# A change to a kernel

A Trainium2 kernel in raw Bass. Each change is traced through the code before it is run; then its result is given, and at the end why.

## The inputs

From the reference program:

~~~python
kernel_name = 'mk_metaformer_d1_conv_nchw128_r4_de9199'
_drawn_inputs = setup_inputs
def setup_inputs(seed: int=0):
    np.random.seed(seed)
    _w = jnp.asarray
    def _rec_inputs():
        import jax
        import jax.numpy as jnp
        _gk = jax.random.key(seed)
        x = -7.109e-05 + 0.9999 * jax.random.normal(jax.random.fold_in(_gk, 1), (8, 32, 64, 64), jnp.float32)
        return x
    x = _rec_inputs()
    def _L0_conv_setup():
        import jax, jax.numpy as jnp
        import numpy as np
        HEADS = 4
        DIM_HEAD = 32
        LN_EPS = 1e-05
        key = jax.random.key(seed)
        k1, k2, k3 = jax.random.split(key, 3)
        B, C, T, F = (8, 32, 64, 64)
        hidden = HEADS * DIM_HEAD
        x = jax.random.normal(k1, (B, C, T, F), dtype=jnp.float32)
        w_qkv = jax.random.normal(k2, (hidden * 3, C), dtype=jnp.float32) * (1.0 / np.sqrt(C))
        b_qkv = jnp.zeros((hidden * 3,), dtype=jnp.float32)
        w_out = jax.random.normal(k3, (C, hidden), dtype=jnp.float32) * (1.0 / np.sqrt(hidden))
        b_out = jnp.zeros((C,), dtype=jnp.float32)
        g_ln = jnp.ones((C,), dtype=jnp.float32)
        return {'x': x, 'w_qkv': w_qkv, 'b_qkv': b_qkv, 'w_out': w_out, 'b_out': b_out, 'g_ln': g_ln}
    _L0_conv_all = _L0_conv_setup()
    _L0_conv_in = {k: v for k, v in _L0_conv_all.items() if k in ('w_qkv', 'b_qkv', 'w_out', 'b_out', 'g_ln')}
    del _L0_conv_all
    def _L0_ffn_setup():
        import jax, jax.numpy as jnp
        import numpy as np
        B, N, D, C, E, K = (8, 2048, 32, 32, 8, 2)
        key = jax.random.key(seed)
        k0, k1, k2 = jax.random.split(key, 3)
        x = jax.random.normal(k0, (B, N, D), dtype=jnp.float32)
        router_w = jax.random.normal(k1, (D, E), dtype=jnp.float32) * 0.05
        router_b = jnp.zeros((E,), dtype=jnp.float32)
        expert_w = jax.random.normal(k2, (E, D, C), dtype=jnp.float32) * (1.0 / np.sqrt(D))
        expert_b = jnp.zeros((E, C), dtype=jnp.float32)
        return {'x': x, 'router_w': router_w, 'router_b': router_b, 'expert_w': expert_w, 'expert_b': expert_b}
    _L0_ffn_all = _L0_ffn_setup()
    _L0_ffn_in = {k: v for k, v in _L0_ffn_all.items() if k in ('router_w', 'router_b', 'expert_w', 'expert_b')}
    del _L0_ffn_all
    return {'x': x, 'L0_conv_w_qkv': _L0_conv_in['w_qkv'], 'L0_conv_b_qkv': _L0_conv_in['b_qkv'], 'L0_conv_w_out': _L0_conv_in['w_out'], 'L0_conv_b_out': _L0_conv_in['b_out'], 'L0_conv_g_ln': _L0_conv_in['g_ln'], 'L0_ffn_router_w': _L0_ffn_in['router_w'], 'L0_ffn_router_b': _L0_ffn_in['router_b'], 'L0_ffn_expert_w': _L0_ffn_in['expert_w'], 'L0_ffn_expert_b': _L0_ffn_in['expert_b']}
def setup_inputs(seed=0):
    import zlib
    import numpy as np
    out = dict(_drawn_inputs(seed))
    spreads = {'L0_conv_b_qkv': (0.0, 2.0),
     'L0_conv_b_out': (0.0, 0.1),
     'L0_conv_g_ln': (1.0, 0.2),
     'L0_ffn_router_b': (0.0, 0.1),
     'L0_ffn_expert_b': (0.0, 0.1)}
    factors = {'L0_conv_w_qkv': 8.0, 'L0_conv_w_out': 8.0}
    for name, (base, spread) in spreads.items():
        noise = np.random.default_rng([zlib.crc32(name.encode()), seed]).standard_normal(out[name].shape)
        drawn = base * np.exp(spread * noise) if base else spread * noise
        out[name] = jnp.asarray(drawn.astype(out[name].dtype))
    for name, factor in factors.items():
        out[name] = (out[name] * factor).astype(out[name].dtype)
    return out
~~~

## The kernel

This version passes the check below. Parts that the changes do not touch are left out, as marked.

~~~python
import concourse.bass as bass
from concourse import mybir
from contextlib import ExitStack
NB, C, N = 8, 32, 4096
HEADS, DH = 4, 32
CH = HEADS * DH
P = 128
G = N // P
J = P // C
T = G // J
E = 8
EPS = 1e-5
EPS_IN = 1e-6
SCALE = DH ** -0.5
QMAX, NORM, KMAX, GATE = 4, 8, 4, 8
QEXP, XT, STACK, KEXP, OUTU = 8, 2, 4, 8, 2
LAST = 26
STEPS = range(LAST)
AT_QEXP = (0, 1, 2, 3, 4, 5, 6, 7)
AT_ATTEND = (2, 3, 4, 5, 6, 7, 8, 9)
AT_HEADS = (3, 5, 7, 9)
AT_SQUARE2 = 10
AT_X2 = 13
AT_CENTER3 = 16
AT_SCALE3 = 21
AT_RSTD2 = (11, 12, 12, 13)
AT_MEAN3 = 15
AT_SQUARE3 = 18
AT_RSTD3 = (18, 19, 19, 20)
AT_SPLIT3 = 22
AT_STACK3 = (0, 1, 2, 3)
AT_ROUTER = 4
AT_ROUTE = (4, 5, 5, 6, 6, 7)
AT_RESIDUAL = 5
AT_E2 = 6
AT_GATES = 7
AT_EXPERTS = (8, 9, 10, 11, 12, 14, 15, 17)
AT_OUT = (9, 10, 11, 12, 13, 15, 16, 18)
AT_XT = (18, 19)
AT_MEAN1 = 20
AT_CENTER1 = 20
AT_SQUARE1 = 21
AT_RSTD1 = (22, 23, 23, 24)
AT_SCALE1 = 0
AT_SPLIT1 = 2
AT_STACK1 = (8, 9, 10, 11)
AT_KMAX = (9, 10, 11, 12)
AT_KROW = 13
AT_KROW_TURN = 14
AT_KROW_ADD = 15
AT_QMAX = (12, 13, 14, 15)
AT_QROWS_TURN = (15, 17)
AT_QROWS_COPY = (16, 18)
AT_KEXP = (16,17,18,19,20,20,21,21)
AT_SUMS = (17,18,19,20,21,22,22,23)
AT_CONTEXT = (23,24,25)
AT_CONTEXT_TURN = (24,25)
EKS = 4
GATEDS = 4
SETUP_V = 34
def build(nc, x, w_qkv, b_qkv, w_out, b_out, g_ln, router_w, router_b, expert_w, expert_b, out):
    f32, f16, u32, i32 = mybir.dt.float32, mybir.dt.float16, mybir.dt.uint32, mybir.dt.int32
    ALU, ACT, AX = mybir.AluOpType, mybir.ActivationFunctionType, mybir.AxisListType
    x_v = x.rearrange("b c (j t) f -> b j c (t f)", j=J)
    out_v = out.rearrange("b c (j t) f -> b j c (t f)", j=J)
    ctx = ExitStack()
    with ctx:
        def sb(name, shape, dt=f32):
            return ctx.enter_context(nc.sbuf_tensor(name, shape, dt))
        def sem(name):
            return ctx.enter_context(nc.semaphore(name))
        ident = sb("ident", [P, P])
        ident16 = sb("ident16", [P, P], f16)
        ones = sb("ones", [P, P])
        headmask = sb("headmask", [P, HEADS, C])
        ctxscale = sb("ctxscale", [P, HEADS, C])
        ctxbias = sb("ctxbias", [P, HEADS, C])
        bout_rep = sb("bout_rep", [P, C])
        bout_mean = sb("bout_mean", [P, 1])
        bout_centered = sb("bout_centered", [P, C])
        g_rep = sb("g_rep", [P, C])
        u_mean = sb("u_mean", [C + 1, HEADS])
        maxpick = sb("maxpick", [P, 16, CH], f16)
        rank = sb("rank", [P, G, E])
        row_high = sb("row_high", [P, 1])
        row_low = sb("row_low", [P, 1])
        w_nat = sb("w_nat", [P, 3, C])
        b_nat = sb("b_nat", [P, 3])
        qk_nat = sb("qk_nat", [P, 2, P])
        v_nat = sb("v_nat", [P, C + 1])
        wo_nat = sb("wo_nat", [C, P])
        wo_block = sb("wo_block", [P, HEADS, C])
        u_mat = sb("u_mat", [C + 1, P])
        NW = 2 * CH + E * C + E
        w_rows = sb("w_rows", [P, NW])
        w_high = sb("w_high", [P, NW], f16)
        w_low = sb("w_low", [P, NW], f16)
        w_stack = sb("w_stack", [P, NW], f16)
        groups = [(0, 2 * CH), (2 * CH, 2 * CH + E * C), (2 * CH + E * C, NW)]
        amax = sb("amax", [P, 3])
        gmax = sb("gmax", [3, 1])
        gpow = sb("gpow", [3, 1])
        gdiag = sb("gdiag", [3, 3])
        wscale = sb("wscale", [P, 3])
        winv = sb("winv", [P, 3])
        ws_q = w_stack[:, 0:CH]
        ws_k = w_stack[:, CH:2 * CH]
        ws_e = w_stack[:, 2 * CH:2 * CH + E * C]
        ws_r = w_stack[:, 2 * CH + E * C:NW]
        x_in = sb("x_in", [P, N // J])
        x_tok = sb("x_tok", [P, 2, G * C])
        LN = (1, 2, 3)
        centered = {k: sb(f"centered{k}", [P, G * C]) for k in LN}
        squares = {k: sb(f"squares{k}", [P, G * C]) for k in LN}
        nsum = {k: sb(f"nsum{k}", [P, G]) for k in LN}
        nmean = {k: sb(f"nmean{k}", [P, G]) for k in LN}
        vsum = {k: sb(f"vsum{k}", [P, G]) for k in LN}
        vari = {k: sb(f"vari{k}", [P, G]) for k in LN}
        root = {k: sb(f"root{k}", [P, G]) for k in LN}
        rr = {k: sb(f"rr{k}", [P, G]) for k in LN}
        ru = {k: sb(f"ru{k}", [P, G]) for k in LN}
        rstd = {k: sb(f"rstd{k}", [P, G]) for k in LN}
        xhat = sb("xhat", [P, G, C + 1])
        xhat3 = sb("xhat3", [P, G, C])
        parts = {k: sb(f"parts{k}", [P, G, P], f16) for k in (1, 3)}
        stack = {k: sb(f"stack{k}", [P, N], f16) for k in (1, 3)}
        kmax = sb("kmax", [P, KMAX])
        nkmax = sb("nkmax", [P, 1])
        kmax_nat = sb("kmax_nat", [P, P], f16)
        ws_kmax = sb("ws_kmax", [P, CH], f16)
        ek = sb("ek", [P, EKS, 4, CH])
        gnat = sb("gnat", [P, P])
        grec = sb("grec", [P, 1])
        gtr = sb("gtr", [C + 1, P])
        mix = sb("mix", [P, P])
        mixz = sb("mixz", [P, P + HEADS])
        nqmax = sb("nqmax", [P, 2, 16 * HEADS])
        qmax_nat = sb("qmax_nat", [P, 2, 2, 16 * HEADS], f16)
        qmax_tr = sb("qmax_tr", [P, 2, P], f16)
        eq = sb("eq", [P, EKS, 4 * P])
        zrec = sb("zrec", [P, 2, 4, HEADS])
        heads = sb("heads", [P, G, CH])
        pairs = sb("pairs", [P, G, 2 * C])
        scaled = sb("scaled", [P, G * C])
        gained = sb("gained", [P, G * C])
        x2 = sb("x2", [P, G * C])
        residual = sb("residual", [P, G * C])
        logit = sb("logit", [P, G, E])
        logit2 = sb("logit2", [P, G, E])
        tie1 = sb("tie1", [P, G, E])
        tie2 = sb("tie2", [P, G, E])
        one1 = sb("one1", [P, G, E])
        one2 = sb("one2", [P, G, E])
        gates = sb("gates", [P, G, E])
        top1 = sb("top1", [P, G])
        top2 = sb("top2", [P, G])
        pick1 = sb("pick1", [P, G])
        pick2 = sb("pick2", [P, G])
        gap = sb("gap", [P, G])
        e2 = sb("e2", [P, G])
        den = sb("den", [P, G])
        g1 = sb("g1", [P, G])
        g2 = sb("g2", [P, G])
        gated = sb("gated", [P, GATEDS, E, 4, C])
        y_out = sb("y_out", [P, N // J])
        wide = ctx.enter_context(nc.psum_tensor("wide", [P, 2, 1024], f32))
        narrow = ctx.enter_context(nc.psum_tensor("narrow", [P, 2, 512], f32))
        sums = ctx.enter_context(nc.psum_tensor("sums", [P, 512], f32))
        small = ctx.enter_context(nc.psum_tensor("small", [P, 512], f32))
        loaded = sem("weights_loaded")
        made = sem("constants_made")
        setup_v = sem("setup_vector_steps")
        setup_t = sem("setup_tensor_steps")
        x_loaded = sem("x_loaded")
        stored = sem("stored")
        wide_full, wide_free = sem("wide_full"), sem("wide_free")
        narrow_full, narrow_free = sem("narrow_full"), sem("narrow_free")
        small_full, small_free = sem("small_full"), sem("small_free")
        mean_ready = {k: sem(f"mean_ready{k}") for k in (1, 3)}
        center_ready = {k: sem(f"center_ready{k}") for k in LN}
        square_ready = {k: sem(f"square_ready{k}") for k in LN}
        rstd_ready = {k: sem(f"rstd_ready{k}") for k in LN}
        xhat_ready = {k: sem(f"xhat_ready{k}") for k in LN}
        high_ready = {k: sem(f"high_ready{k}") for k in (1, 3)}
        parts_ready = {k: sem(f"parts_ready{k}") for k in (1, 3)}
        kmax_nat_ready = sem("kmax_nat_ready")
        ek_used = sem("ek_used")
        mixz_ready = sem("mixz_ready")
        qmax_nat_ready = sem("qmax_nat_ready")
        x2_ready = sem("x2_ready")
        residual_ready = sem("residual_ready")
        gap_ready, e2_ready = sem("gap_ready"), sem("e2_ready")
        probs_ready, gates_ready = sem("probs_ready"), sem("gates_ready")
        gated_used = sem("gated_used")
        out_full = sem("out_full")
        y_ready = sem("y_ready")
        y_free = sem("y_free")
        ln1_v, kq_v = sem("layernorm1_vector_steps"), sem("key_query_vector_steps")
        norm_v = sem("normalise_vector_steps")
        ln23_v, route_v = sem("layernorm23_vector_steps"), sem("route_vector_steps")
        heads_p, ln2_p, gates_p = sem("heads_pool_steps"), sem("layernorm2_pool_steps"), sem("gates_pool_steps")
        LN1_V, KQ_V, LN23_V, ROUTE_V = 10, 5, 19, 14
        class Chain:
            def __init__(self, eng, s, base):
                self.eng, self.s, self.base, self.n = eng, s, base, 0
            def inc(self, ins):
                ins.then_inc(self.s, 1)
                self.n += 1
                return self
            def wait(self):
                self.eng.wait_ge(self.s, self.base + self.n)
        class Places:
            def __init__(self, i, cur, prev, nxt, ahead):
                if isinstance(i, int):
                    a, b, c, d = (min(max(i + k, 0), NB) for k in (2, 1, 0, -1))
                    self.w, self.n, self.s = 8 * b + 8 * c + 8 * d, 2 * a + 12 * b + 8 * c + 4 * d, 6 * b + d
                else:
                    self.w, self.n, self.s = 24 * i, 26 * i + 12, 7 * i + 5
                w = n = s = 0
                self.qexp, self.norm, self.gate, self.kmax, self.qmax = {}, {}, {}, {}, {}
                self.xt, self.kexp, self.stack = {}, {}, {1: {}, 3: {}}
                if prev:
                    self.logit, s = s, s + 1
                if nxt:
                    self.ktr, self.qtr, self.ctx, self.gtr, self.mix = s, s + 1, s + 3, s + 4, s + 5
                for step in STEPS:
                    for there, table, at in ((ahead, self.xt, AT_XT), (prev, self.stack[3], AT_STACK3),
                                             (cur, self.qexp, AT_QEXP), (nxt, self.stack[1], AT_STACK1),
                                             (nxt, self.kexp, AT_KEXP)):
                        for unit, its_step in enumerate(at):
                            if there and its_step == step:
                                table[unit], n = n, n + 1
                    for there, table, at in ((cur, self.norm, AT_ATTEND), (prev, self.gate, AT_EXPERTS),
                                             (nxt, self.kmax, AT_KMAX), (nxt, self.qmax, AT_QMAX)):
                        for unit, its_step in enumerate(at):
                            if there and its_step == step:
                                table[unit], w = w, w + 1
        def run(engine, iteration):
            iteration(-2, False, False, False, True)
            iteration(-1, False, False, True, True)
            iteration(0, True, False, True, True)
            with engine.Fori(1, NB - 2) as i:
                iteration(i, True, True, True, True)
            iteration(NB - 2, True, True, True, False)
            iteration(NB - 1, True, True, False, False)
            iteration(NB, False, True, False, False)
        def units(there, at, step):
            return [unit for unit, its_step in enumerate(at) if there and its_step == step]
        def wait_slot(eng, free, at, slots):
            if isinstance(at, int) and at < slots:
                return
            eng.wait_ge(free, at - slots + 1)
        block = ctx.enter_context(nc.Block())
        @block.sync
        def _(sp):
            def load(b):
                sp.dma_start(x_in[:, :], x_v[bass.ds(b, 1)].rearrange("b j c i -> (b j) c i")).then_inc(x_loaded, 16)
            load(0)
            sp.dma_start(w_nat[:, :, :], w_qkv.rearrange("(s p) c -> p s c", p=P)).then_inc(loaded, 16)
            sp.dma_start(b_nat[:, :], b_qkv.rearrange("(s p) -> p s", p=P),
                         allow_slow_non_contiguous=True).then_inc(loaded, 16)
            sp.dma_start(wo_nat[:, :], w_out).then_inc(loaded, 16)
            sp.dma_start(bout_rep[:, :], b_out.partition_broadcast(P)).then_inc(loaded, 16)
            sp.dma_start(g_rep[:, :], g_ln.partition_broadcast(P)).then_inc(loaded, 16)
            sp.wait_ge(made, 1)
            lo, hi = groups[1]
            for r in range(3):
                rows = slice(C * r, C * r + C)
                sp.dma_start(w_rows[rows, lo:hi].rearrange("d (e c) -> d e c", e=E),
                             expert_w.rearrange("e d c -> d e c")).then_inc(loaded, 16)
                sp.dma_start(w_rows[rows, hi:NW], router_w).then_inc(loaded, 16)
            for r in (96, 97):
                sp.dma_start(w_rows[r:r + 1, lo:hi],
                             expert_b.rearrange("e c -> (e c)").unsqueeze(0)).then_inc(loaded, 16)
                sp.dma_start(w_rows[r:r + 1, hi:NW], router_b.unsqueeze(0)).then_inc(loaded, 16)
            def store(b):
                sp.wait_ge(y_ready, OUTU * b + OUTU)
                sp.dma_start(out_v[bass.ds(b, 1)].rearrange("b j c i -> (b j) c i"), y_out[:, :]).then_inc(stored, 16)
                sp.wait_ge(stored, 16 * b + 16)
                sp.sem_inc(y_free, 1)
            def load_next(b):
                sp.wait_ge(mean_ready[1], b)
                load(b)
            sp.sem_inc(y_free, 1)
            load_next(1)
            load_next(2)
            with sp.Fori(1, NB - 2) as i:
                load_next(i + 2)
                store(i - 1)
            for b in range(NB - 3, NB):
                store(b)
        @block.gpsimd
        def _(pool):
            nc.gpsimd.memset(w_rows[:], 0.0).then_inc(made, 1)
            nc.gpsimd.memset(ones[:], 1.0).then_inc(made, 1)
            nc.gpsimd.memset(maxpick[:], 0.0).then_inc(made, 1)
            nc.gpsimd.memset(qk_nat[:], 0.0).then_inc(made, 1)
            nc.gpsimd.memset(kmax_nat[:], 0.0).then_inc(made, 1)
            nc.gpsimd.memset(gnat[:], 0.0).then_inc(made, 1)
            nc.gpsimd.memset(xhat[:, :, C:C + 1], 1.0).then_inc(made, 1)
            for k in (1, 3):
                nc.gpsimd.memset(parts[k][:, :, 96:P], 1.0).then_inc(made, 1)
            pool.wait_ge(made, 9)
            nc.gpsimd.affine_select(out=ident[:], in_=ones[:], pattern=[[-1, P]], compare_op=ALU.is_equal,
                                    fill=0.0, base=0, channel_multiplier=1).then_inc(made, 1)
            nc.gpsimd.affine_select(out=ident16[:], in_=ones[:], pattern=[[-1, P]], compare_op=ALU.is_equal,
                                    fill=0.0, base=0, channel_multiplier=1).then_inc(made, 1)
            nc.gpsimd.affine_select(out=headmask[:], in_=ones[:].rearrange("p (h c) -> p h c", h=HEADS),
                                    pattern=[[-DH, HEADS], [0, C]], compare_op=ALU.is_ge,
                                    fill=0.0, base=0, channel_multiplier=1).then_inc(made, 1)
            nc.gpsimd.affine_select(out=maxpick[:].rearrange("p t (h d) -> p t h d", h=HEADS),
                                    in_=maxpick[:].rearrange("p t (h d) -> p t h d", h=HEADS),
                                    pattern=[[-HEADS, 16], [-1, HEADS], [0, DH]], compare_op=ALU.not_equal,
                                    fill=1.0, base=0, channel_multiplier=1).then_inc(made, 1)
            nc.gpsimd.affine_select(out=row_high[:], in_=ones[:, 0:1], pattern=[[0, 1]], compare_op=ALU.is_ge,
                                    fill=0.0, base=63, channel_multiplier=-1).then_inc(made, 1)
            nc.gpsimd.affine_select(out=row_low[:], in_=ones[:, 0:1], pattern=[[0, 1]], compare_op=ALU.is_ge,
                                    fill=0.0, base=-64, channel_multiplier=1).then_inc(made, 1)
            pool.wait_ge(made, 15)
            nc.gpsimd.affine_select(out=headmask[:], in_=headmask[:], pattern=[[DH, HEADS], [0, C]],
                                    compare_op=ALU.is_ge, fill=0.0, base=DH - 1,
                                    channel_multiplier=-1).then_inc(made, 1)
            nc.gpsimd.affine_select(out=maxpick[:].rearrange("p t (h d) -> p t h d", h=HEADS),
                                    in_=maxpick[:].rearrange("p t (h d) -> p t h d", h=HEADS),
                                    pattern=[[-HEADS, 16], [-1, HEADS], [0, DH]], compare_op=ALU.not_equal,
                                    fill=1.0, base=-64, channel_multiplier=1).then_inc(made, 1)
            nc.gpsimd.affine_select(out=row_high[:], in_=row_high[:], pattern=[[0, 1]], compare_op=ALU.not_equal,
                                    fill=1.0, base=-96, channel_multiplier=1).then_inc(made, 1)
            nc.gpsimd.affine_select(out=row_low[:], in_=row_low[:], pattern=[[0, 1]], compare_op=ALU.is_ge,
                                    fill=0.0, base=95, channel_multiplier=-1).then_inc(made, 1)
            pool.wait_ge(made, 19)
            nc.gpsimd.affine_select(out=row_low[:], in_=row_low[:], pattern=[[0, 1]], compare_op=ALU.not_equal,
                                    fill=1.0, base=-97, channel_multiplier=1).then_inc(made, 1)
            nc.gpsimd.iota(rank[:], pattern=[[0, G], [-1, E]], base=E, channel_multiplier=0,
                           allow_small_or_imprecise_dtypes=True).then_inc(made, 1)
            def per_tile(stat):
                return stat[:].unsqueeze(2).broadcast_to([P, G, C])
            def tiles(flat):
                return flat.rearrange("p (g c) -> p g c", c=C)
            def center(k, src, b):
                pool.wait_ge(mean_ready[k], b + 1)
                nc.gpsimd.tensor_tensor(tiles(centered[k][:]), tiles(src), per_tile(nmean[k]),
                                        ALU.add).then_inc(center_ready[k], 1)
            def scale(k, dst, b):
                pool.wait_ge(rstd_ready[k], b + 1)
                return nc.gpsimd.tensor_tensor(dst, tiles(centered[k][:]), per_tile(rstd[k]), ALU.mult)
            def over_experts(stat):
                return stat[:].unsqueeze(2).broadcast_to([P, G, E])
            def make_gates(c, g):
                pool.wait_ge(probs_ready, g + 1)
                c.inc(nc.gpsimd.tensor_tensor(one1[:], one1[:], over_experts(g1), ALU.mult))
                c.inc(nc.gpsimd.tensor_tensor(one2[:], one2[:], over_experts(g2), ALU.mult))
                c.wait()
                nc.gpsimd.tensor_tensor(gates[:], one1[:], one2[:], ALU.add).then_inc(gates_ready, 1)
            def sum_heads(pos, c, f, q):
                pool.wait_ge(wide_free, pos.w + pos.norm[2 * q + 1] + 1)
                here = slice(8 * q, 8 * q + 8)
                c.inc(nc.gpsimd.tensor_tensor(pairs[:, here, :], heads[:, here, 0:2 * C], heads[:, here, 2 * C:4 * C],
                                              ALU.add))
                c.wait()
                c.inc(nc.gpsimd.tensor_tensor(tiles(centered[2][:])[:, here, :], pairs[:, here, 0:C],
                                              pairs[:, here, C:2 * C], ALU.add))
                c.wait()
                nc.gpsimd.tensor_tensor(tiles(gained[:])[:, here, :], tiles(centered[2][:])[:, here, :],
                                        g_rep[:].unsqueeze(1).broadcast_to([P, 8, C]),
                                        ALU.mult).then_inc(center_ready[2], 1)
# ... lines 367 to 394 left out
        def _(act):
            act.wait_ge(setup_v, SETUP_V)
            def square(k, b):
                act.wait_ge(center_ready[k], 4 * b + 4 if k == 2 else b + 1)
                nc.scalar.activation(squares[k][:], centered[k][:], ACT.Square).then_inc(square_ready[k], 1)
            def copy_stack(k, pos, u):
                act.wait_ge(narrow_full, pos.n + pos.stack[k][u] + 1)
                nc.scalar.copy(stack[k][:, 1024 * u:1024 * u + 1024],
                               narrow[:, pos.stack[k][u] % 2, :].bitcast(f16)).then_inc(narrow_free, 1)
            def high_parts(k, b, src):
                act.wait_ge(xhat_ready[k], b + 1)
                nc.scalar.copy(parts[k][:, :, 0:C], src).then_inc(high_ready[k], 1)
                nc.scalar.copy(parts[k][:, :, 2 * C:3 * C], src).then_inc(parts_ready[k], 1)
            def key_exp(pos, n, u):
                act.wait_ge(narrow_full, pos.n + pos.kexp[u] + 1)
                if not (isinstance(n, int) and KEXP * n + u < EKS):
                    act.wait_ge(ek_used, KEXP * n + u - EKS + 1)
                nc.scalar.activation(ek[:, u % EKS, :, :].rearrange("p a b -> p (a b)"),
                                     narrow[:, pos.kexp[u] % 2, :], ACT.Exp,
                                     scale=wscale[:, 0:1]).then_inc(narrow_free, 1)
            def query_exp(pos, u):
                act.wait_ge(narrow_full, pos.n + pos.qexp[u] + 1)
                if u >= EKS:
                    act.wait_ge(wide_full, pos.w + pos.norm[u - EKS] + 1)
                nc.scalar.activation(eq[:, u % EKS, :], narrow[:, pos.qexp[u] % 2, :], ACT.Exp,
                                     scale=wscale[:, 0:1]).then_inc(narrow_free, 1)
            def copy_output(g, u):
                act.wait_ge(out_full, OUTU * g + u + 1)
                if u == 0:
                    act.wait_ge(y_free, g + 1)
                nc.scalar.copy(y_out[:, 512 * u:512 * u + 512], sums[:, :]).then_inc(y_ready, 1)
            def iteration(i, cur, prev, nxt, ahead):
                f, g, n, m, pos = i, i - 1, i + 1, i + 2, Places(i, cur, prev, nxt, ahead)
                for step in STEPS:
                    for u in units(ahead, AT_XT, step):
# ... lines 430 to 432 left out
                        nc.scalar.copy(x_tok[:, m % 2, 512 * u:512 * u + 512],
                                       narrow[:, pos.xt[u] % 2, :]).then_inc(narrow_free, 1)
                    for u in units(prev, AT_STACK3, step):
                        copy_stack(3, pos, u)
# ... lines 437 to 457 left out
                    if cur and step == AT_SQUARE3:
                        square(3, f)
                    for u in units(nxt, AT_KEXP, step):
                        key_exp(pos, n, u)
                    if prev and step in AT_OUT[3::4]:
# ... lines 463 to 467 left out
        def _(dve):
# ... lines 469 to 529 left out
            def tiles(flat):
                return flat.rearrange("p (g c) -> p g c", c=C)
            def over_experts(stat):
                return stat[:].unsqueeze(2).broadcast_to([P, G, E])
            def mean(k, c, src):
                c.inc(nc.vector.tensor_reduce(nsum[k][:], tiles(src), AX.X, ALU.add, negate=True))
                c.wait()
                nc.vector.tensor_scalar(nmean[k][:], nsum[k][:], 1.0 / C, None, ALU.mult).then_inc(mean_ready[k], 1)
# ... lines 538 to 568 left out
            def low_part(k, b, src):
                dve.wait_ge(high_ready[k], b + 1)
                nc.vector.tensor_tensor(parts[k][:, :, C:2 * C], src, parts[k][:, :, 0:C],
                                        ALU.subtract).then_inc(parts_ready[k], 1)
            def query_max(pos, c, u):
                half = u // 2
                dve.wait_ge(wide_full, pos.w + pos.qmax[u] + 1)
                nc.vector.tensor_reduce(nqmax[:, half, 32 * (u % 2):32 * (u % 2) + 32],
                                        wide[:, pos.qmax[u] % 2, :].rearrange("p (a d) -> p a d", d=DH),
                                        AX.X, ALU.max, negate=True).then_inc(wide_free, 1)
                if u % 2:
                    dve.wait_ge(wide_free, pos.w + pos.qmax[u] + 1)
                    c.inc(nc.vector.tensor_copy(qmax_nat[:, half, 0, :], nqmax[:, half, :]))
                    c.wait()
                    nc.vector.tensor_tensor(qmax_nat[:, half, 1, :], nqmax[:, half, :], qmax_nat[:, half, 0, :],
                                            ALU.subtract).then_inc(qmax_nat_ready, 1)
            def copy_query_max(pos, half):
                dve.wait_ge(small_full, pos.s + pos.qtr + half + 1)
                nc.vector.tensor_copy(qmax_tr[:, half, :],
                                      small[:, 0:P // 2].bitcast(f16)).then_inc(small_free, 1)
            def normalise(pos, c, u):
                dve.wait_ge(wide_full, pos.w + pos.norm[u] + 1)
                src = wide[:, pos.norm[u] % 2, :].rearrange("p (t c) -> p t c", t=4)
                c.inc(nc.vector.reciprocal(zrec[:, u % 2, :, :], src[:, :, P:P + HEADS]))
                c.wait()
                nc.vector.tensor_tensor(
                    heads[:, 4 * u:4 * u + 4, :].rearrange("p t (h c) -> p t h c", h=HEADS),
                    src[:, :, 0:P].rearrange("p t (h c) -> p t h c", h=HEADS),
                    zrec[:, u % 2, :, :].unsqueeze(3).broadcast_to([P, 4, HEADS, C]),
                    ALU.mult).then_inc(wide_free, 1)
            def key_max(pos, u):
                dve.wait_ge(wide_full, pos.w + pos.kmax[u] + 1)
                nc.vector.tensor_reduce(kmax[:, u:u + 1], wide[:, pos.kmax[u] % 2, :], AX.X,
                                        ALU.max).then_inc(wide_free, 1)
            def key_max_parts(pos, c):
                dve.wait_ge(wide_free, pos.w + pos.kmax[KMAX - 1] + 1)
                c.inc(nc.vector.tensor_reduce(nkmax[:], kmax[:], AX.X, ALU.max, negate=True))
                c.wait()
                c.inc(nc.vector.tensor_copy(kmax_nat[:, 98:99], nkmax[:]))
                c.wait()
                nc.vector.tensor_tensor(kmax_nat[:, 99:100], nkmax[:], kmax_nat[:, 98:99],
                                        ALU.subtract).then_inc(kmax_nat_ready, 1)
            def weights_with_key_max(pos):
                dve.wait_ge(small_full, pos.s + pos.ktr + 1)
                nc.vector.tensor_tensor(ws_kmax[:], ws_k, small[:, 0:P // 2].bitcast(f16),
                                        ALU.add).then_inc(small_free, 1)
            def context(pos, c, n, part):
                if part == 0:
                    dve.wait_ge(small_full, pos.s + pos.ctx + 1)
                    c.inc(nc.vector.reciprocal(grec[:], small[:, C:C + 1]))
                    c.wait()
                    nc.vector.tensor_scalar(gnat[:, 0:C + 1], small[:, 0:C + 1], grec[:], None,
                                            ALU.mult).then_inc(small_free, 1)
                elif part == 1:
                    dve.wait_ge(small_full, pos.s + pos.gtr + 1)
                    nc.vector.tensor_copy(gtr[:], small[0:C + 1, 0:P]).then_inc(small_free, 1)
                else:
                    dve.wait_ge(small_full, pos.s + pos.mix + 1)
                    nc.vector.tensor_tensor(mix[:], small[:, 0:P], ctxscale[:].rearrange("p h c -> p (h c)"),
                                            ALU.mult).then_inc(small_free, 1)
                    dve.wait_ge(small_free, pos.s + pos.mix + 1)
                    nc.vector.tensor_tensor(mixz[:, 0:P], mix[:], ctxbias[:].rearrange("p h c -> p (h c)"),
                                            ALU.add).then_inc(mixz_ready, 1)
            def route(pos, c, g, part):
                def step(ins):
                    c.inc(ins)
                    c.wait()
                if part == 0:
                    dve.wait_ge(small_free, pos.s + pos.logit + 1)
                    step(nc.vector.tensor_reduce(top1[:], logit[:], AX.X, ALU.max))
                    step(nc.vector.tensor_tensor(tie1[:], logit[:], over_experts(top1), ALU.is_equal))
                elif part == 1:
                    step(nc.vector.tensor_tensor(tie1[:], tie1[:], rank[:], ALU.mult))
                    step(nc.vector.tensor_reduce(pick1[:], tie1[:], AX.X, ALU.max))
                elif part == 2:
                    step(nc.vector.tensor_tensor(one1[:], tie1[:], over_experts(pick1), ALU.is_equal))
                    step(nc.vector.scalar_tensor_tensor(logit2[:].rearrange("p g e -> p (g e)"),
                                                        one1[:].rearrange("p g e -> p (g e)"), -3.0e38,
                                                        logit[:].rearrange("p g e -> p (g e)"), ALU.mult, ALU.add))
                elif part == 3:
                    step(nc.vector.tensor_reduce(top2[:], logit2[:], AX.X, ALU.max))
                    nc.vector.tensor_tensor(gap[:], top2[:], top1[:], ALU.subtract).then_inc(gap_ready, 1)
                    step(nc.vector.tensor_tensor(tie2[:], logit2[:], over_experts(top2), ALU.is_equal))
                elif part == 4:
                    step(nc.vector.tensor_tensor(tie2[:], tie2[:], rank[:], ALU.mult))
                    step(nc.vector.tensor_reduce(pick2[:], tie2[:], AX.X, ALU.max))
                    step(nc.vector.tensor_tensor(one2[:], tie2[:], over_experts(pick2), ALU.is_equal))
                elif part == 5:
                    dve.wait_ge(e2_ready, g + 1)
                    step(nc.vector.tensor_scalar(den[:], e2[:], 1.0, None, ALU.add))
                    step(nc.vector.reciprocal(g1[:], den[:]))
                    step(nc.vector.tensor_scalar(g1[:], g1[:], wscale[:, 1:2], None, ALU.mult))
                    nc.vector.tensor_tensor(g2[:], g1[:], e2[:], ALU.mult).then_inc(probs_ready, 1)
            def gate(pos, g, u):
                dve.wait_ge(wide_full, pos.w + pos.gate[u] + 1)
                if u == 0:
                    dve.wait_ge(gates_ready, g + 1)
                if u >= GATEDS:
                    dve.wait_ge(gated_used, GATE * g + u - GATEDS + 1)
                nc.vector.tensor_tensor(
                    gated[:, u % GATEDS, :, :, :].rearrange("p e t c -> p t e c"),
                    wide[:, pos.gate[u] % 2, :].rearrange("p (t e c) -> p t e c", t=4, e=E),
                    gates[:, 4 * u:4 * u + 4, :].unsqueeze(3).broadcast_to([P, 4, E, C]),
                    ALU.mult).then_inc(wide_free, 1)
            def iteration(i, cur, prev, nxt, ahead):
                f, g, n, m, pos = i, i - 1, i + 1, i + 2, Places(i, cur, prev, nxt, ahead)
                c1, ckq, cn = Chain(dve, ln1_v, LN1_V * m), Chain(dve, kq_v, KQ_V * n), Chain(dve, norm_v, NORM * f)
                c23, cr = Chain(dve, ln23_v, LN23_V * f), Chain(dve, route_v, ROUTE_V * g)
                for step in STEPS:
                    if ahead and step == AT_MEAN1:
                        dve.wait_ge(narrow_free, pos.n + pos.xt[XT - 1] + 1)
                        mean(1, c1, x_tok[:, m % 2, :])
                    for u in units(cur, AT_ATTEND, step):
                        normalise(pos, cn, u)
                    for part in units(nxt, AT_CONTEXT, step):
                        context(pos, ckq, n, part)
                    for part in units(ahead, AT_RSTD1, step):
                        inverse_root(1, c1, m, EPS_IN, part)
                    for part in units(prev, AT_ROUTE, step):
                        route(pos, cr, g, part)
                    if nxt and step == AT_SPLIT1:
                        low_part(1, n, xhat[:, :, 0:C])
                    for u in units(prev, AT_EXPERTS, step):
                        gate(pos, g, u)
                    for u in units(nxt, AT_KMAX, step):
                        key_max(pos, u)
                    if nxt and step == AT_KROW:
                        key_max_parts(pos, ckq)
                    for u in units(nxt, AT_QMAX, step):
                        query_max(pos, ckq, u)
                    if nxt and step == AT_KROW_ADD:
                        weights_with_key_max(pos)
                    for part in units(cur, AT_RSTD2, step):
                        inverse_root(2, c23, f, EPS, part)
                    if cur and step == AT_MEAN3:
                        dve.wait_ge(x2_ready, f + 1)
                        mean(3, c23, x2[:])
                    for half in units(nxt, AT_QROWS_COPY, step):
                        copy_query_max(pos, half)
                    for part in units(cur, AT_RSTD3, step):
                        inverse_root(3, c23, f, EPS, part)
                    if cur and step == AT_SPLIT3:
                        low_part(3, f, xhat3[:])
                assert not ahead or c1.n == LN1_V, c1.n
                assert not nxt or ckq.n == KQ_V, ckq.n
                assert not cur or c23.n == LN23_V, c23.n
                assert not prev or cr.n == ROUTE_V, cr.n
            run(dve, iteration)
        @block.tensor
        def _(pe):
            def mm(dst, lhs, rhs, start=True, stop=True):
                return nc.tensor.matmul(dst, lhs, rhs, start=start, stop=stop)
            def tr(dst, src, idt, start=True, stop=True):
                return nc.tensor.matmul(dst, src, idt, is_transpose=True, start=start, stop=stop)
            pe.wait_ge(made, 11)
            pe.wait_ge(setup_v, 7)
            for s in range(2):
                tr(wide[:, 0, P * s:P * s + P], qk_nat[:, s, :], ident[:])
            tr(wide[:, 0, 256:256 + C], wo_nat[:, :], ident[0:C, 0:C]).then_inc(setup_t, 1)
            pe.wait_ge(setup_v, 18)
            tr(wide[0:3, 1, 0:P], amax[:, :], ident[:])
            mm(wide[0:C + 1, 1, 512:512 + P], v_nat[:, :],
               wo_block[:].rearrange("p h c -> p (h c)")).then_inc(setup_t, 1)
            pe.wait_ge(setup_v, 25)
            mm(wide[:, 0, 0:3], ones[0:3, :], gdiag[:, :]).then_inc(setup_t, 1)
            pe.wait_ge(setup_v, SETUP_V)
            def to_tokens(pos, m, u):
                if u == 0:
                    pe.wait_ge(x_loaded, 16 * m + 16)
                wait_slot(pe, narrow_free, pos.n + pos.xt[u], 2)
                for t in range(4):
                    ins = tr(narrow[:, pos.xt[u] % 2, P * t:P * t + P],
                             x_in[:, 512 * u + P * t:512 * u + P * t + P], ident[:])
                ins.then_inc(narrow_full, 1)
            def query_logits_by_token(pos, u):
                wait_slot(pe, wide_free, pos.w + pos.qmax[u], 2)
                for t in range(8):
                    tile = P * (8 * u + t)
                    ins = mm(wide[:, pos.qmax[u] % 2, P * t:P * t + P], stack[1][:, tile:tile + P], ws_q)
                ins.then_inc(wide_full, 1)
            def query_max_rows(pos, n, half):
                pe.wait_ge(qmax_nat_ready, 2 * n + half + 1)
                wait_slot(pe, small_free, pos.s + pos.qtr + half, 1)
                tr(small[:, 0:P // 2].bitcast(f16),
                   qmax_nat[:, half, :, :].rearrange("p a b -> p (a b)"), ident16[:]).then_inc(small_full, 1)
            def attend(pos, u):
                pe.wait_ge(narrow_free, pos.n + pos.qexp[u] + 1)
                wait_slot(pe, wide_free, pos.w + pos.norm[u], 2)
                for t in range(4):
                    ins = mm(wide[:, pos.norm[u] % 2, 256 * t:256 * t + P + HEADS],
                             eq[:, u % EKS, P * t:P * t + P], mixz[:, :])
                ins.then_inc(wide_full, 1)
            def query_logits(pos, u):
                half = u // 4
                wait_slot(pe, narrow_free, pos.n + pos.qexp[u], 2)
                slot = pos.qexp[u] % 2
                mm(narrow[:, slot, :], ws_q, stack[1][:, 512 * u:512 * u + 512], stop=False)
                for t in range(4):
                    ins = mm(narrow[:, slot, P * t:P * t + P], maxpick[:, 4 * (u % 4) + t, :],
                             qmax_tr[:, half, :], start=False, stop=(t == 3))
                ins.then_inc(narrow_full, 1)
            def make_stack(k, pos, b, u):
                if u == 0:
                    pe.wait_ge(parts_ready[k], 2 * b + 2)
                wait_slot(pe, narrow_free, pos.n + pos.stack[k][u], 2)
                for t in range(8):
                    ins = tr(narrow[:, pos.stack[k][u] % 2, P // 2 * t:P // 2 * t + P // 2].bitcast(f16),
                             parts[k][:, 8 * u + t, :], ident16[:])
                ins.then_inc(narrow_full, 1)
            def key_logits_by_channel(pos, u):
                pe.wait_ge(narrow_free, pos.n + pos.stack[1][u] + 1)
                wait_slot(pe, wide_free, pos.w + pos.kmax[u], 2)
                for h in range(2):
                    at = 1024 * u + 512 * h
                    ins = mm(wide[:, pos.kmax[u] % 2, 512 * h:512 * h + 512], ws_k, stack[1][:, at:at + 512])
                ins.then_inc(wide_full, 1)
            def key_logits_by_token(pos, u):
                if u == 0:
                    pe.wait_ge(small_free, pos.s + pos.ktr + 1)
                wait_slot(pe, narrow_free, pos.n + pos.kexp[u], 2)
                for t in range(4):
                    tile = P * (4 * u + t)
                    ins = mm(narrow[:, pos.kexp[u] % 2, P * t:P * t + P], stack[1][:, tile:tile + P], ws_kmax[:])
                ins.then_inc(narrow_full, 1)
            def sum_context(pos, n, u):
                pe.wait_ge(narrow_free, pos.n + pos.kexp[u] + 1)
                if u == 0:
                    wait_slot(pe, small_free, pos.s + pos.ctx, 1)
                for t in range(4):
                    ins = mm(small[:, 0:C + 1], ek[:, u % EKS, t, :], xhat[:, 4 * u + t, :],
                             start=(u == 0 and t == 0), stop=(u == KEXP - 1 and t == 3))
                ins.then_inc(ek_used, 1)
                if u == KEXP - 1:
                    pe.wait_ge(ek_used, KEXP * n + KEXP)
                    pe.sem_inc(small_full, 1)
            def key_max_row(pos, f):
                pe.wait_ge(kmax_nat_ready, f + 1)
                wait_slot(pe, small_free, pos.s + pos.ktr, 1)
                tr(small[:, 0:P // 2].bitcast(f16), kmax_nat[:, :], ident16[:]).then_inc(small_full, 1)
            def mix_context(pos, part):
                if part == 0:
                    wait_slot(pe, small_free, pos.s + pos.gtr, 1)
                    tr(small[:, 0:P], gnat[:, :], ident[:]).then_inc(small_full, 1)
                else:
                    pe.wait_ge(small_free, pos.s + pos.gtr + 1)
                    mm(small[:, 0:P], gtr[:, :], u_mat[:, :]).then_inc(small_full, 1)
            def router(pos):
                pe.wait_ge(narrow_free, pos.n + pos.stack[3][STACK - 1] + 1)
                wait_slot(pe, small_free, pos.s + pos.logit, 1)
                for t in range(G):
                    ins = mm(small[:, E * t:E * t + E], stack[3][:, P * t:P * t + P], ws_r)
                ins.then_inc(small_full, 1)
            def experts(pos, u):
                wait_slot(pe, wide_free, pos.w + pos.gate[u], 2)
                for t in range(4):
                    tile = P * (4 * u + t)
                    ins = mm(wide[:, pos.gate[u] % 2, 256 * t:256 * t + 256], stack[3][:, tile:tile + P], ws_e)
                ins.then_inc(wide_full, 1)
            def add_experts(pos, g, v):
                pe.wait_ge(wide_free, pos.w + pos.gate[v] + 1)
                if v == 0:
                    pe.wait_ge(residual_ready, g + 1)
                if v % 4 == 0:
                    if not (isinstance(g, int) and g == 0 and v == 0):
                        pe.wait_ge(y_ready, OUTU * g + v // 4)
                dst = sums[:, P * (v % 4):P * (v % 4) + P]
                for e in range(E):
                    ins = tr(dst, gated[:, v % GATEDS, e, :, :].rearrange("p t c -> p (t c)"), ident[:], start=(e == 0), stop=False)
                ins.then_inc(gated_used, 1)
                ins = tr(dst, residual[:, P * v:P * v + P], ident[:], start=False, stop=True)
                if v % 4 == 3:
                    ins.then_inc(out_full, 1)
            def iteration(i, cur, prev, nxt, ahead):
                f, g, n, m, pos = i, i - 1, i + 1, i + 2, Places(i, cur, prev, nxt, ahead)
                for step in STEPS:
                    for u in units(ahead, AT_XT, step):
                        to_tokens(pos, m, u)
                    for u in units(prev, AT_STACK3, step):
                        make_stack(3, pos, g, u)
                    for u in units(cur, AT_QEXP, step):
                        query_logits(pos, u)
                    for u in units(nxt, AT_STACK1, step):
                        make_stack(1, pos, n, u)
                    if prev and step == AT_ROUTER:
                        router(pos)
                    for u in units(nxt, AT_KEXP, step):
                        key_logits_by_token(pos, u)
                    for u in units(cur, AT_ATTEND, step):
# ... lines 857 to 859 left out
                    for u in units(prev, AT_EXPERTS, step):
                        experts(pos, u)
                    for u in units(nxt, AT_KMAX, step):
                        key_logits_by_channel(pos, u)
                    if nxt and step == AT_KROW_TURN:
                        key_max_row(pos, n)
                    for u in units(nxt, AT_QMAX, step):
                        query_logits_by_token(pos, u)
                    for u in units(prev, AT_OUT, step):
                        add_experts(pos, g, u)
                    for half in units(nxt, AT_QROWS_TURN, step):
                        query_max_rows(pos, n, half)
                    for u in units(nxt, AT_SUMS, step):
                        sum_context(pos, n, u)
                    for part in units(nxt, AT_CONTEXT_TURN, step):
                        mix_context(pos, part)
            run(pe, iteration)
_INS = ['x', 'L0_conv_w_qkv', 'L0_conv_b_qkv', 'L0_conv_w_out', 'L0_conv_b_out', 'L0_conv_g_ln',
        'L0_ffn_router_w', 'L0_ffn_router_b', 'L0_ffn_expert_w', 'L0_ffn_expert_b']
def kernel(**inputs):
# ... lines 880 to 885 left out
    for name in _INS:
        a = _np.ascontiguousarray(inputs[name])
        arrays[f"in_{name}_dram"] = a
        args.append(nc.dram_tensor(f"in_{name}_dram", a.shape, _mybir.dt.from_np(a.dtype), kind="ExternalInput").ap())
    out = nc.dram_tensor("out_dram", (8, 32, 64, 64), _mybir.dt.float32, kind="ExternalOutput").ap()
# ... lines 891 to 894 left out
~~~

## The check

Each version is built for the chip and then run in the instruction-level simulator with its race detector on. The run must end, and the outputs must be finite and agree with the reference within bounds. A version can fail by a data race, a semaphore race, a deadlock, NaN or inf, wrong values, a read of memory that it has not written, or a refusal by the build. The simulator fills memory that was never written with NaN and refuses most reads of bytes that still belong to an earlier tile. The race detector takes semaphore waits and drains, with what follows from them, as order. Queue order serves between TensorE's matmuls and transposes, except in the row-tile case below; on another engine it does not order a compute instruction's write after an earlier compute instruction's read, whatever the distance. It also counts as data races, when nothing orders them, two engines on one PSUM bank and 32-partition quadrant, reads included; two matmuls from different row tiles of one tiling mode into one bank and quadrant; and two Pool instructions in which different Q7 cores both read or both write the same 16 partitions, the cores being counted from each operand's start partition. A wait on an engine's compute instruction covers its earlier compute instructions. Most reads of SBUF or PSUM bytes last written under another tensor's name are refused, padding included.

## Change 1, to the kernel above

~~~diff
--- before.py
+++ after.py
@@ -44,15 +44,15 @@
 AT_SCALE1 = 0
 AT_SPLIT1 = 2
 AT_STACK1 = (8, 9, 10, 11)
-AT_KMAX = (9, 10, 11, 12)
-AT_KROW = 13
-AT_KROW_TURN = 14
-AT_KROW_ADD = 15
-AT_QMAX = (12, 13, 14, 15)
-AT_QROWS_TURN = (15, 17)
-AT_QROWS_COPY = (16, 18)
-AT_KEXP = (16,17,18,19,20,20,21,21)
-AT_SUMS = (17,18,19,20,21,22,22,23)
+AT_KMAX = (11,12,13,14)
+AT_KROW = 14
+AT_KROW_TURN = 15
+AT_KROW_ADD = 16
+AT_QMAX = (9, 10, 11, 12)
+AT_QROWS_TURN = (12,13)
+AT_QROWS_COPY = (13,14)
+AT_KEXP = (17,17,18,18,19,20,21,21)
+AT_SUMS = (18,18,19,19,20,21,22,22)
 AT_CONTEXT = (23,24,25)
 AT_CONTEXT_TURN = (24,25)
 EKS = 4
@@ -222,7 +222,7 @@
                 if prev:
                     self.logit, s = s, s + 1
                 if nxt:
-                    self.ktr, self.qtr, self.ctx, self.gtr, self.mix = s, s + 1, s + 3, s + 4, s + 5
+                    self.qtr, self.ktr, self.ctx, self.gtr, self.mix = s, s + 2, s + 3, s + 4, s + 5
                 for step in STEPS:
                     for there, table, at in ((ahead, self.xt, AT_XT), (prev, self.stack[3], AT_STACK3),
                                              (cur, self.qexp, AT_QEXP), (nxt, self.stack[1], AT_STACK1),
~~~

### Trace

1. The diff, hunk by hunk.
   - `AT_KMAX` moves from (9,10,11,12) to (11,12,13,14). It touches `wide` slots, `stack[1]`, `ws_k` and `kmax`.
   - `AT_KROW`, `AT_KROW_TURN` and `AT_KROW_ADD` each move one step later, to 14, 15 and 16. They touch `kmax_nat`, `small` and `ws_kmax`.
   - `AT_QMAX` moves from (12,13,14,15) to (9,10,11,12). It touches `wide` slots, `stack[1]`, `ws_q` and `nqmax`.
   - `AT_QROWS_TURN` becomes (12,13) and `AT_QROWS_COPY` becomes (13,14). They touch `small`, `qmax_nat` and `qmax_tr`.
   - `AT_KEXP` and `AT_SUMS` are respaced. They touch `narrow`, `ek`, `ek_used` and `small`.
   - In `Places`, `qtr` is now s and s+1, and `ktr` is s+2. This renumbers the uses of `small`.

2. Does the new `AT_KMAX` keep its inputs ready and its slot numbers in queue order? `key_logits_by_channel` begins with `pe.wait_ge(narrow_free, pos.n + pos.stack[1][u] + 1)`, so it names the copy it reads. Within a step, `Places` numbers norm, gate, kmax, qmax. TensorE issues attend, experts, kmax, qmax, and the Vector loop uses that order too. Iteration -1 gives wide numbers qmax0=0 (step 9), qmax1=1 (step 10), kmax0=2 and qmax2=3 (step 11), kmax1=4 and qmax3=5 (step 12), kmax2=6, kmax3=7. The total stays at 8, matching the `8 * b` term. The numbering agrees on both sides.

3. Key maximum row: `key_max_parts` runs at Vector step 14, after `key_max(3)` in the same step. It waits on `wide_free` for `pos.kmax[KMAX - 1] + 1`, which is 8 in iteration -1 and is reached by the eighth Vector release. TensorE's `key_max_row` at step 15 waits for `kmax_nat_ready`. `weights_with_key_max` is at step 16, before `AT_KEXP` begins at 17, and `key_logits_by_token` waits on `small_free` for `ktr + 1`. Nothing is open here.

4. The new `AT_QMAX` reads `stack[1]`. Who orders that read after its write? The read is `stack[1][:, tile:tile + P]` with `tile = P * (8 * u + t)`. Unit u therefore reads columns 1024u to 1024u+1023, exactly what `copy_stack(1, pos, u)` writes on ScalarE before `.then_inc(narrow_free, 1)`. The only wait in `query_logits_by_token` is `wait_slot(pe, wide_free, pos.w + pos.qmax[u], 2)`.

   Under the old tables, `key_logits_by_channel` unit 3 came first in step 12, and its wait covered all four stack copies. That cover left with the move, because `AT_KMAX` now starts at 11.

5. Run iteration -1 by hand: `nxt` and `ahead` are true, `cur` and `prev` are false.
   - `Places(-1)` clamps to a=1, b=c=d=0, so `pos.n` = 2 and `pos.w` = 0. The `stack[1]` numbers are 0, 1, 2, 3, so they are global narrow uses 2, 3, 4, 5.
   - Step 8: `make_stack` unit 0 waits `narrow_free` >= 2-2+1 = 1, transposes, and increments `narrow_full`.
   - Step 9: `make_stack` unit 1 waits `narrow_free` >= 3-2+1 = 2. Those two increments are the `x_tok` copies of iteration -2.
   - Still step 9: `query_logits_by_token` unit 0 calls `wait_slot` with 0 < 2 and returns with no wait at all. Its eight matmuls read `stack[1][:, 0:1024]`.
   - The ScalarE copy of stack unit 0 raises `narrow_free` from 2 to 3. Nothing on the TensorE queue has asked for 3.
   - The lines left out at 857 to 859 sit under `units(cur, AT_ATTEND, step)`, which is empty here, so they cannot supply the wait.

6. Could another semaphore give the order transitively? With `cur` and `prev` false, TensorE's steps 0 to 9 hold only the two stack makes and this call. `parts_ready[1]` >= 0+2 covers parts, which are produced before the transposes. `make_stack` unit 0 is itself what the ScalarE copy waits on through `narrow_full`, so no earlier TensorE wait can imply the copy. The read is unordered with the write.

7. Units 1 to 3 in the same trip: step 10 makes stack unit 2 after waiting `narrow_free` >= 3, covering unit 0 only, then qmax1 reads unit 1, which needs 4. `wait_slot` for wide use 1 also returns at once. Step 11 makes unit 3 after waiting for 4, but then kmax0 waits only for its own unit 0, at 3; qmax2 needs 5. The slot wait for wide use 3 is `wide_free` >= 2, a Vector release of qmax1, whose chain goes back to TensorE and not to the copy of unit 2. At step 12 kmax1 asks for 4 and qmax3 needs 6. All four units are one copy or more short.

8. A middle trip: at step 9 `attend` unit 7 waits for `qexp[7]`, whose number is one below `stack[1][0]`. The slot wait of qmax0 rests on normalise 7, which comes from TensorE. The printed lines again leave the copy of unit 0 uncovered. In these trips the bytes would hold the previous batch's stack if read early.

9. What is seen on the first trip? `stack[1]` has never been written then. TensorE does eight transposes and reads columns 0 to 127, while ScalarE copies 1024 fp16 elements, which the Trainium skill puts at about 0.83 ns per element plus a fixed cost. Eight 128-column transposes may well finish sooner, so an early read of unwritten bytes is possible. That depends on timing, whereas the missing order does not.

10. The `small` renumbering and `AT_QROWS`: `query_max` units 1 and 3 fall at steps 10 and 12, so `qmax_nat_ready` meets the turns at 12 and 13. The copies at 13 and 14 precede the key row turn at 15. Uses qtr, qtr+1, ktr, ctx follow queue order. Rewriting `qmax_tr` at steps 13 and 14 follows the query matmuls of steps 0 to 7 through later `small_full` increments. No deadlock appears.

11. `AT_KEXP` and `AT_SUMS`: every sum follows its exp in TensorE order, at 17,17,18,18,19,20,21,21 against 18,18,19,19,20,21,22,22. `key_exp(4)` waits `ek_used` for sum 0, issued at step 18, and its logits come at 19. At steps 18 and 19 the XT unit is numbered and issued before kexp. `ckq` still counts 2+2+1 = 5. These hold.

12. Weighing: the TensorE read of `stack[1]` against the ScalarE `copy_stack` write is unordered on every schedule, first at step 9 of iteration -1. A read of unwritten bytes, or values from the previous batch, is a timing-dependent consequence of the same gap. The forecast is a data race on `stack[1]`.

Verdict before the run: it fails with a data race (chance of passing: 3 in 100).

### Result

The version read memory that it had not written, or went out of bounds.

~~~text
RuntimeError: Attempt to read data for sbuf tensor stack1 (id: 74) accessed memory that's uninitialized
~~~

## Trying a fix

Steps 4 to 7 found this fault. `stack1` in the message is `stack[1]`, read by `query_logits_by_token`, first at step 9 of iteration -1, without waiting for the ScalarE copy. The id 74 only labels that tensor. The repair gives every unit its own `narrow_free` wait.

~~~diff
--- before.py
+++ after.py
@@ -742,4 +742,5 @@
                 ins.then_inc(narrow_full, 1)
             def query_logits_by_token(pos, u):
+                pe.wait_ge(narrow_free, pos.n + pos.stack[1][u] + 1)
                 wait_slot(pe, wide_free, pos.w + pos.qmax[u], 2)
                 for t in range(8):
~~~

In iteration -1 the four units now wait for 3, 4, 5 and 6, each covering exactly the 1024 columns read. Each copy's transposes are issued one step earlier, so the wait can be met, and a later ScalarE release follows the counted ones. The remaining risk is a second fault hidden by the early read, in the left-out lines or the reordered `small` uses; the printed counts and queue orders agree, so a pass is likely. Chance of passing: 93 in 100.

The patched version passed the check.

The run confirms that the change passes with one wait added ahead of the matmuls of `query_logits_by_token`; it was not run on a chip. The patch cures the fault and leaves all the new tables and the renumbering in place. It gives up the overlap of a query unit with the ScalarE copy of the same columns, which was never safe. The printed code shows no other place to mend: `key_logits_by_channel` kept its wait.

## Why change 1 failed

The rule is the Trainium skill's: engines run in parallel and synchronise only through semaphores, so every read must be ordered after its producer's copy, by a wait of its own or by one that its queue has already passed. Before the change, `key_logits_by_channel` unit 3 stood ahead of the first query unit in step 12 and lent it that wait. The gap is real on a chip: it could multiply leftover bytes, or the previous batch's stack later on (not run).

The trace in hindsight. Steps 4 to 7 found the cause and their counts hold. Step 12 went wrong by forecasting the race as what the run would report. What step 9 says is true, but it stops short of judging which report comes first.

Step 9 says that the transposes "may well finish sooner" and that an early read "is possible", but it puts no total on either duration. The printed code has only `make_stack` unit 1, eight transposes, between the event that releases copy 0 and the read. By the Trainium skill's timings, the 1024-column copy takes about 186 + 853 = 1039 ns, against 56 to 107 ns for each back-to-back matmul of 128 columns, at most about 860 ns for eight if the transposes keep that rate. The printed code has no memset of `stack[1]` and no earlier writer. An early read there stops at bytes that nothing has written.

Step 12's statement that the pair is unordered on every schedule is right, but it does not decide which report comes first. The patched version showed no second fault.

To carry over. When a schedule change moves a consumer ahead of another consumer whose wait covered both, check whether a wait that still stands ahead of the moved one covers the producer, and if none does, give it its own. If the unordered read falls on the buffer's first use, the report may be an uninitialised read and not a race.
